# A change to a kernel

A Trainium2 kernel in raw Bass. Each change is traced through the code before it is run; then its result is given, and at the end why.

## The inputs

The reference program's inputs, by name, type and shape:

~~~text
x: float32 [32, 128, 128]
cond_1024: float32 [32, 128]
fside_Bx1x1024x16_0: float32 [32, 1, 128, 16]
itok_B_14_1018: int32 [32]
L0_cond_W_f: float32 [128, 128]
L0_cond_b_f: float32 [128]
L0_cond_W_i: float32 [128, 128]
L0_cond_b_i: float32 [128]
L0_cond_W_h: float32 [128, 128]
L0_cond_b_h: float32 [128]
L1_cond_W_router: float32 [8, 256]
L1_cond_router_bias: float32 [8]
L1_cond_s_w1: float32 [2, 256, 128]
L1_cond_s_w3: float32 [2, 256, 128]
L1_cond_s_w2: float32 [2, 128, 256]
L1_cond_r_w1: float32 [8, 128, 128]
L1_cond_r_w2: float32 [8, 128, 128]
L2_cond_W: float32 [128, 128]
L2_cond_fc_bias: float32 [128]
~~~

## The kernel

This version passes the check below.

~~~python
import concourse.bass as bass
from concourse import mybir
from contextlib import ExitStack
B, S, D = 32, 128, 128
R = 16
E = 8
SHARED = 2
GB = 4
N = GB * S
GROUPS = B // GB
PAD = S + 1
EPS = 1e-8
KEEP = 0.8
BIG = 3.0e38
SU = SHARED * 2
NH = 6
WF, WI, WH = 0, 1, 2
W1, W3, WR = 0, SU, 2 * SU
UPS = 2 * SU + E
X_CHUNKS = ((0, 1), (1, 2), (2, 3), (3, GROUPS))
COND, BIASES, ROUTER, ROUTE_BIAS, INDEX, RANK = 0, B, B + 4, B + 4 + 2 * E, B + 4 + 3 * E, B + 6 + 3 * E
SMALL = RANK + E
GATE_STEPS = 23
SETUP_STEPS = 8
def build(nc, xT, small_in, vT, uD, itok, gatesT, s1T, s3T, s2T, r1T, r2T, wlT, c_eye, outT):
    F32, F32R, I32 = mybir.dt.float32, mybir.dt.float32r, mybir.dt.int32
    ALU, ACT, AX = mybir.AluOpType, mybir.ActivationFunctionType, mybir.AxisListType
    gate_dram = nc.dram_tensor("gate_dram", [GROUPS, E, N], F32, kind="Internal").ap()
    with ExitStack() as ctx:
        def sb(name, shape, dt=F32):
            return ctx.enter_context(nc.sbuf_tensor(name, shape, dt))
        def sem(name):
            return ctx.enter_context(nc.semaphore(name))
        w_gate = sb("w_gate", [128, 3, 128])
        w_raw = sb("w_raw", [128, UPS, 128])
        w_hi = sb("w_hi", [128, UPS, 128], F32R)
        w_lo = sb("w_lo", [128, UPS, 128], F32R)
        w_down = sb("w_down", [128, SU + E, 128])
        w_lin = sb("w_lin", [128, 128])
        small = sb("small", [128, SMALL])
        wr_raw = small[:, ROUTER:ROUTER + 2 * E].rearrange("p (h e) -> p h e", h=2)
        cond = small[:, COND:COND + B]
        biases = small[:, BIASES:BIASES + 4]
        route_bias = small[:, ROUTE_BIAS:ROUTE_BIAS + E]
        rank = small[:, RANK:RANK + E]
        index = small[:, INDEX:INDEX + 2]
        cond_weight = sb("cond_weight", [128, B, E])
        eye = sb("eye", [128, 128])
        eps_col = sb("eps_col", [128, 1])
        ones = sb("ones", [128, 128])
        scan_mask = sb("scan_mask", [128, GB * PAD])
        tok_i = sb("tok_i", [128, B], I32)
        tok_f = sb("tok_f", [128, B])
        keep = sb("keep", [128, B])
        all_zero = sb("all_zero", [128, B])
        hit_a = sb("hit_a", [128, B])
        hit_b = sb("hit_b", [128, B])
        gain = sb("gain", [128, B])
        bias2 = sb("bias2", [128, B])
        route_cond = sb("route_cond", [128, B * E])
        x_all = sb("x_all", [128, B * S])
        forget = sb("forget", [128, N])
        inp = sb("inp", [128, N])
        gate_sum = sb("gate_sum", [128, N])
        log_sum = sb("log_sum", [128, N])
        inv_sum = sb("inv_sum", [128, N])
        forget_norm = sb("forget_norm", [128, N])
        inp_cand = sb("inp_cand", [128, N])
        new_info = sb("new_info", [128, N])
        log_ret = sb("log_ret", [128, GB * PAD])
        log_cum = sb("log_cum", [128, GB * PAD])
        scaling = sb("scaling", [128, N])
        retained = sb("retained", [128, N])
        scaled = sb("scaled", [128, GB * PAD])
        scaled_cum = sb("scaled_cum", [128, GB * PAD])
        hidden = sb("hidden", [128, N])
        x1 = [sb(f"x1_{p}", [128, N]) for p in range(2)]
        x1_hi = [sb(f"x1_hi{p}", [128, N], F32R) for p in range(2)]
        x1_lo = [sb(f"x1_lo{p}", [128, N], F32R) for p in range(2)]
        logits = sb("logits", [128, GB * E])
        score = sb("score", [128, GB * E])
        t8 = {n: sb(n, [128, GB, E]) for n in
              ("biased", "top1", "ranked1", "one1", "rest", "top2", "ranked2", "one2", "chosen", "kept", "even",
               "gate_a")}
        t1 = {n: sb(n, [128, GB]) for n in
              ("max1", "first1", "max2", "first2", "denom", "denom_eps", "inv_denom", "valid", "gain_valid",
               "fallback")}
        gate_pad = sb("gate_pad", [128, 128])
        gate_T = sb("gate_T", [GB * E, 128])
        gates = [sb(f"gates{p}", [128, E * N]) for p in range(2)]
        silu = [sb(f"silu{p}", [128, N]) for p in range(2)]
        h_shared = sb("h_shared", [128, SU, N])
        h_gated = [sb(f"h_gated{p}", [128, N]) for p in range(NH)]
        x2 = sb("x2", [128, N])
        v_in = [sb(f"v_in{p}", [128, 128]) for p in range(2)]
        u_in = [sb(f"u_in{p}", [128, N]) for p in range(2)]
        w_eff = [sb(f"w_eff{p}", [128, N]) for p in range(2)]
        x3 = sb("x3", [128, N])
        out_sb = sb("out_sb", [128, N])
        bank = [ctx.enter_context(nc.psum_tensor(f"bank{i}", [128, N], F32)) for i in range(8)]
        ACC, ROUTE, LINEAR = bank[5], bank[6], bank[7]
        LOWRANK = bank[0]
        PAIRS = ((bank[1], bank[2]), (bank[3], bank[4]), (bank[0], bank[1]), (bank[2], bank[3]))
        GATE_BANKS = (bank[4], bank[0], bank[1])
        UP = (bank[2], bank[3], bank[4], bank[0], bank[1], bank[2], bank[3], bank[4])
        wg_loaded, small_loaded, consts_loaded = sem("wg_loaded"), sem("small_loaded"), sem("consts_loaded")
        s1_loaded, s3_loaded, r1_loaded = sem("s1_loaded"), sem("s3_loaded"), sem("r1_loaded")
        down_loaded = sem("down_loaded")
        x_loaded = [sem(f"x{c}_loaded") for c in range(len(X_CHUNKS))]
        v_loaded = [sem(f"v_loaded{p}") for p in range(2)]
        u_loaded = [sem(f"u_loaded{p}") for p in range(2)]
        gate_stored = sem("gate_stored")
        gates_loaded = [[sem(f"gates_loaded{p}{h}") for h in range(2)] for p in range(2)]
        out_stored = sem("out_stored")
        pool_ready, pads_ready = sem("pool_ready"), sem("pads_ready")
        keep_ready, kept_counted = sem("keep_ready"), sem("kept_counted")
        setup_step, cond_routed, route_cond_ready = sem("setup_step"), sem("cond_routed"), sem("route_cond_ready")
        shared_split, routed_split = sem("shared_split"), sem("routed_split")
        gates_mm = sem("gates_mm")
        forget_ready, inp_ready, inp_cand_ready = sem("forget_ready"), sem("inp_ready"), sem("inp_cand_ready")
        gate_sum_ready, log_sum_ready, inv_sum_ready = sem("gate_sum_ready"), sem("log_sum_ready"), sem("inv_sum_ready")
        forget_norm_ready, new_info_ready = sem("forget_norm_ready"), sem("new_info_ready")
        log_ret_ready, log_cum_ready = sem("log_ret_ready"), sem("log_cum_ready")
        scaling_ready, retained_ready = sem("scaling_ready"), sem("retained_ready")
        scaled_ready, scaled_cum_ready, hidden_ready = sem("scaled_ready"), sem("scaled_cum_ready"), sem("hidden_ready")
        x1_ready, x1_hi_ready, x1_lo_ready = sem("x1_ready"), sem("x1_hi_ready"), sem("x1_lo_ready")
        route_mm, logits_ready, score_ready = sem("route_mm"), sem("logits_ready"), sem("score_ready")
        gate_step, gates_T_mm, gates_T_ready = sem("gate_step"), sem("gates_T_mm"), sem("gates_T_ready")
        shared_mm, silu_ready, h_shared_ready = sem("shared_mm"), sem("silu_ready"), sem("h_shared_ready")
        expert_mm, gelu_ready, h_gated_ready, down_mm = sem("expert_mm"), sem("gelu_ready"), sem("h_gated_ready"), sem("down_mm")
        x2_ready = sem("x2_ready")
        lowrank_mm, w_eff_ready, linear_mm = sem("lowrank_mm"), sem("w_eff_ready"), sem("linear_mm")
        act2_ready, x3_ready, out_ready = sem("act2_ready"), sem("x3_ready"), sem("out_ready")
        block = ctx.enter_context(nc.Block())
        def cols(g):
            return slice(g * N, (g + 1) * N)
        def seq(t):
            return t[:].rearrange("p (b s) -> p b s", b=GB)
        @block.sync
        def _(sp):
            def load_x(c):
                a, b = X_CHUNKS[c]
                sp.dma_start(x_all[:, a * N:b * N], xT[:, a * N:b * N]).then_inc(x_loaded[c], 16)
            def load_lowrank(g):
                if g >= 2:
                    sp.wait_ge(lowrank_mm, g - 1)
                sp.dma_start(v_in[g % 2][0:GB * R], vT[:, g * D:(g + 1) * D]).then_inc(v_loaded[g % 2], 16)
                sp.dma_start(u_in[g % 2][0:GB * R], uD[:, cols(g)]).then_inc(u_loaded[g % 2], 16)
            def spread_gates(g):
                sp.wait_ge(gates_T_ready, g + 1)
                sp.dma_start(gate_dram[g].rearrange("e (b t) -> b e t", b=GB), gate_T[:]).then_inc(gate_stored, 16)
                sp.wait_ge(gate_stored, 16 * (g + 1))
                if g >= 2:
                    sp.wait_ge(h_gated_ready, E * (g - 1))
                for h in range(2):
                    half = gate_dram[g, h * E // 2:(h + 1) * E // 2].rearrange("e t -> (e t)")
                    sp.dma_start(gates[g % 2][:, h * E * N // 2:(h + 1) * E * N // 2],
                                 half.partition_broadcast(128)).then_inc(gates_loaded[g % 2][h], 16)
            def store(g):
                sp.wait_ge(out_ready, g + 1)
                sp.dma_start(outT[:, cols(g)], out_sb[:]).then_inc(out_stored, 16)
            load_x(0)
            load_x(1)
            sp.dma_start(w_raw[:, W1:W3, :], s1T).then_inc(s1_loaded, 16)
            sp.dma_start(w_raw[:, W3:WR, :], s3T).then_inc(s3_loaded, 16)
            sp.wait_ge(pool_ready, 3)
            load_lowrank(0)
            sp.dma_start(w_lin[:], wlT).then_inc(consts_loaded, 16)
            sp.dma_start(w_raw[:, WR:UPS, :], r1T).then_inc(r1_loaded, 16)
            sp.dma_start(eye[:], c_eye).then_inc(consts_loaded, 16)
            sp.dma_start(w_down[:, 0:SU], s2T).then_inc(down_loaded, 16)
            sp.dma_start(w_down[:, SU:], r2T).then_inc(down_loaded, 16)
            load_x(2)
            load_lowrank(1)
            load_x(3)
            spread_gates(0)
            load_lowrank(2)
            spread_gates(1)
            for g in range(2, GROUPS):
                store(g - 2)
                if g + 1 < GROUPS:
                    load_lowrank(g + 1)
                spread_gates(g)
            store(GROUPS - 2)
            store(GROUPS - 1)
            sp.wait_ge(out_stored, 16 * GROUPS)
        @block.scalar
        def _(act):
            def load_table(name):
                nc.scalar.preload_act_table_set(name)
            def sigmoids(g):
                act.wait_ge(gates_mm, 3 * g + 1)
                if g >= 1:
                    act.wait_ge(forget_norm_ready, g)
                nc.scalar.activation(forget[:], GATE_BANKS[0][:], ACT.Sigmoid, bias=biases[:, 0:1])\
                    .then_inc(forget_ready, 1)
                act.wait_ge(gates_mm, 3 * g + 2)
                if g >= 1:
                    act.wait_ge(inp_cand_ready, g)
                nc.scalar.activation(inp[:], GATE_BANKS[1][:], ACT.Sigmoid, bias=biases[:, 1:2]).then_inc(inp_ready, 1)
            def inverses(g):
                act.wait_ge(gate_sum_ready, g + 1)
                nc.scalar.activation(log_sum[:], gate_sum[:], ACT.Ln, bias=eps_col[:, 0:1]).then_inc(log_sum_ready, 1)
                act.wait_ge(log_sum_ready, g + 1)
                if g >= 1:
                    act.wait_ge(new_info_ready, g)
                nc.scalar.activation(inv_sum[:], log_sum[:], ACT.Exp, scale=-1.0).then_inc(inv_sum_ready, 1)
            def retentions(g):
                act.wait_ge(forget_norm_ready, g + 1)
                nc.scalar.activation(seq(log_ret)[:, :, 1:PAD], seq(forget_norm), ACT.Ln, bias=eps_col[:, 0:1])\
                    .then_inc(log_ret_ready, 1)
            def scalings(g):
                act.wait_ge(log_cum_ready, g + 1)
                if g >= 1:
                    act.wait_ge(scaled_ready, g)
                for j in range(GB):
                    last = nc.scalar.activation(scaling[:, j * S:(j + 1) * S], log_cum[:, j * PAD:j * PAD + S], ACT.Exp,
                                                scale=-1.0, bias=log_cum[:, j * PAD + S:(j + 1) * PAD])
                last.then_inc(scaling_ready, 1)
                if g >= 1:
                    act.wait_ge(hidden_ready, g)
                nc.scalar.activation(seq(retained), seq(log_cum)[:, :, 1:PAD], ACT.Exp).then_inc(retained_ready, 1)
            def scores(g):
                act.wait_ge(logits_ready, g + 1)
                nc.scalar.activation(score[:], logits[:], ACT.Sigmoid).then_inc(score_ready, 1)
            def split_x1(g):
                act.wait_ge(x1_ready, g + 1)
                nc.scalar.activation(x1_hi[g % 2][:], x1[g % 2][:], ACT.Copy).then_inc(x1_hi_ready, 1)
            def silus(g):
                for s in range(SU):
                    k = SU * g + s
                    act.wait_ge(shared_mm, k + 1)
                    if k >= 2:
                        act.wait_ge(h_shared_ready, k - 1)
                    nc.scalar.activation(silu[s % 2][:], PAIRS[s][0][:], ACT.Silu).then_inc(silu_ready, 1)
            def gelu(g, e):
                act.wait_ge(expert_mm, E * g + e + 1)
                nc.scalar.activation(UP[e][:], UP[e][:], ACT.Gelu).then_inc(gelu_ready, 1)
            def linear(g):
                act.wait_ge(linear_mm, g + 1)
                if g == 0:
                    act.wait_ge(setup_step, SETUP_STEPS)
                for j in range(GB):
                    last = nc.scalar.activation(LINEAR[:, j * S:(j + 1) * S], LINEAR[:, j * S:(j + 1) * S], ACT.Gelu,
                                                bias=bias2[:, GB * g + j:GB * g + j + 1])
                last.then_inc(act2_ready, 1)
            def output(g):
                act.wait_ge(x3_ready, g + 1)
                if g >= 1:
                    act.wait_ge(out_stored, 16 * g)
                for j in range(GB):
                    last = nc.scalar.activation(out_sb[:, j * S:(j + 1) * S], x3[:, j * S:(j + 1) * S], ACT.Copy,
                                                scale=gain[:, GB * g + j:GB * g + j + 1])
                last.then_inc(out_ready, 1)
            load_table("sigmoid_and_others")
            act.dma_start(w_gate[:], gatesT).then_inc(wg_loaded, 16)
            act.dma_start(small[:], small_in).then_inc(small_loaded, 16)
            act.dma_start(tok_i[:], itok.partition_broadcast(128)).then_inc(small_loaded, 16)
            act.wait_ge(small_loaded, 32)
            act.wait_ge(pads_ready, 4)
            sigmoids(0)
            load_table("natural_log_exp_and_others")
            inverses(0)
            retentions(0)
            scalings(0)
            load_table("sigmoid_and_others")
            sigmoids(1)
            scores(0)
            for g in range(GROUPS):
                nxt = g + 1 < GROUPS
                if g == 1:
                    load_table("sigmoid_and_others")
                    scores(1)
                if g >= 1 and nxt:
                    load_table("natural_log_exp_and_others")
                    inverses(g + 1)
                    if g >= 2:
                        output(g - 2)
                    retentions(g + 1)
                    scalings(g + 1)
                elif g >= 2:
                    output(g - 2)
                load_table("silu_and_others")
                silus(g)
                if g == 0:
                    load_table("natural_log_exp_and_others")
                    inverses(1)
                    retentions(1)
                    scalings(1)
                elif nxt:
                    split_x1(g + 1)
                if nxt:
                    load_table("sigmoid_and_others")
                    if g >= 1:
                        scores(g + 1)
                    if g + 2 < GROUPS:
                        sigmoids(g + 2)
                load_table("gelu_and_others")
                for e in range(E):
                    gelu(g, e)
                    if e == 1 and g >= 1:
                        linear(g - 1)
                    if e == 3 and g == 0:
                        split_x1(1)
            output(GROUPS - 2)
            linear(GROUPS - 1)
            output(GROUPS - 1)
        @block.gpsimd
        def _(pool):
            nc.gpsimd.memset(ones[:], 1.0).then_inc(pool_ready, 1)
            for p in range(2):
                nc.gpsimd.memset(v_in[p][:], 0.0)
                last = nc.gpsimd.memset(u_in[p][:], 0.0)
                last.then_inc(pool_ready, 1)
            nc.gpsimd.memset(gate_pad[:], 0.0).then_inc(pool_ready, 1)
            def new_infos(g):
                pool.wait_ge(inv_sum_ready, g + 1)
                pool.wait_ge(inp_cand_ready, g + 1)
                nc.gpsimd.tensor_tensor(new_info[:], inp_cand[:], inv_sum[:], ALU.mult).then_inc(new_info_ready, 1)
            def scale(g):
                pool.wait_ge(scaling_ready, g + 1)
                pool.wait_ge(new_info_ready, g + 1)
                pool.wait_ge(scaled_cum_ready, g)
                nc.gpsimd.tensor_tensor(seq(scaled)[:, :, 1:PAD], seq(scaling), seq(new_info), ALU.mult)\
                    .then_inc(scaled_ready, 1)
            def split_x1(g):
                pool.wait_ge(x1_hi_ready, g + 1)
                nc.gpsimd.tensor_tensor(x1_lo[g % 2][:], x1[g % 2][:], x1_hi[g % 2][:].bitcast(F32), ALU.subtract)\
                    .then_inc(x1_lo_ready, 1)
            def gate_total(g):
                pool.wait_ge(forget_ready, g + 1)
                pool.wait_ge(inp_ready, g + 1)
                pool.wait_ge(log_sum_ready, g)
                nc.gpsimd.tensor_tensor(gate_sum[:], forget[:], inp[:], ALU.add).then_inc(gate_sum_ready, 1)
            gate_total(1)
            for g in range(GROUPS - 1):
                new_infos(g + 1)
                scale(g + 1)
                split_x1(g + 1)
                if g + 2 < GROUPS:
                    gate_total(g + 2)
        @block.vector
        def _(dve):
            tt = nc.vector.tensor_tensor
            def normalize(g):
                dve.wait_ge(inv_sum_ready, g + 1)
                if g >= 1:
                    dve.wait_ge(log_ret_ready, g)
                tt(forget_norm[:], forget[:], inv_sum[:], ALU.mult).then_inc(forget_norm_ready, 1)
            def retention(g):
                dve.wait_ge(log_ret_ready, g + 1)
                if g >= 1:
                    dve.wait_ge(retained_ready, g)
                nc.vector.tensor_tensor_scan(log_cum[:], scan_mask[:], log_ret[:], 0.0, ALU.mult, ALU.add)\
                    .then_inc(log_cum_ready, 1)
            def scaled_sum(g):
                dve.wait_ge(scaled_ready, g + 1)
                nc.vector.tensor_tensor_scan(scaled_cum[:], scan_mask[:], scaled[:], 0.0, ALU.mult, ALU.add)\
                    .then_inc(scaled_cum_ready, 1)
            def hidden_state(g):
                dve.wait_ge(scaled_cum_ready, g + 1)
                dve.wait_ge(retained_ready, g + 1)
                for j in range(GB):
                    last = nc.vector.scalar_tensor_tensor(
                        hidden[:, j * S:(j + 1) * S], retained[:, j * S:(j + 1) * S], cond[:, GB * g + j:GB * g + j + 1],
                        scaled_cum[:, j * PAD + 1:(j + 1) * PAD], ALU.mult, ALU.add)
                last.then_inc(hidden_ready, 1)
            def residual1(g):
                dve.wait_ge(hidden_ready, g + 1)
                tt(x1[g % 2][:], hidden[:], x_all[:, cols(g)], ALU.add).then_inc(x1_ready, 1)
            def candidates(g):
                dve.wait_ge(gates_mm, 3 * g + 3)
                dve.wait_ge(inp_ready, g + 1)
                if g >= 1:
                    dve.wait_ge(new_info_ready, g)
                nc.vector.scalar_tensor_tensor(inp_cand[:], GATE_BANKS[2][:], biases[:, 2:3], inp[:], ALU.add, ALU.mult)\
                    .then_inc(inp_cand_ready, 1)
            def route_logits(g):
                dve.wait_ge(route_mm, g + 1)
                if g >= 1:
                    dve.wait_ge(score_ready, g)
                tt(logits[:], ROUTE[:, 0:GB * E], route_cond[:, g * GB * E:(g + 1) * GB * E], ALU.add)\
                    .then_inc(logits_ready, 1)
            sc = score[:].rearrange("p (b e) -> p b e", b=GB)
            gate_out = gate_pad[:, 0:GB * E].rearrange("p (b e) -> p b e", b=GB)
            def wide(t):
                return t[:].unsqueeze(2).to_broadcast([128, GB, E])
            def per_expert(t):
                return t.unsqueeze(1).to_broadcast([128, GB, E])
            def gate_link(g, done):
                def link(ins, wait=True):
                    nonlocal done
                    ins.then_inc(gate_step, 1)
                    done += 1
                    if wait:
                        dve.wait_ge(gate_step, GATE_STEPS * g + done)
                return link
            def mark_top(link, a, src):
                link(nc.vector.tensor_reduce(t1["max" + a][:], t8[src][:], AX.X, ALU.max))
                link(tt(t8["top" + a][:], t8[src][:], wide(t1["max" + a]), ALU.is_equal))
            def mark_first(link, a):
                link(tt(t8["ranked" + a][:], t8["top" + a][:], per_expert(rank), ALU.mult))
                link(nc.vector.tensor_reduce(t1["first" + a][:], t8["ranked" + a][:], AX.X, ALU.max))
                link(tt(t8["one" + a][:], t8["ranked" + a][:], wide(t1["first" + a]), ALU.is_equal))
            def top_first(g):
                link = gate_link(g, 0)
                dve.wait_ge(score_ready, g + 1)
                if g >= 1:
                    dve.wait_ge(gates_T_mm, g)
                link(tt(t8["biased"][:], sc, per_expert(route_bias), ALU.add))
                mark_top(link, "1", "biased")
            def one_first(g):
                mark_first(gate_link(g, 3), "1")
            def top_second(g):
                link = gate_link(g, 6)
                link(nc.vector.scalar_tensor_tensor(t8["rest"][:], t8["one1"][:], -BIG, t8["biased"][:],
                                                    ALU.mult, ALU.add))
                mark_top(link, "2", "rest")
            def one_second(g):
                mark_first(gate_link(g, 9), "2")
            def chosen_sum(g):
                link = gate_link(g, 12)
                link(tt(t8["chosen"][:], t8["one1"][:], t8["one2"][:], ALU.add))
                link(tt(t8["kept"][:], t8["chosen"][:], sc, ALU.mult))
                link(nc.vector.tensor_reduce(t1["denom"][:], t8["kept"][:], AX.X, ALU.add))
            def chosen_inverse(g):
                link = gate_link(g, 15)
                link(nc.vector.tensor_scalar(t1["denom_eps"][:], t1["denom"][:], 1e-9, None, ALU.add), wait=False)
                link(nc.vector.tensor_scalar(t1["valid"][:], t1["denom"][:], 1e-9, None, ALU.is_gt))
                link(nc.vector.reciprocal(t1["inv_denom"][:], t1["denom_eps"][:]), wait=False)
                link(nc.vector.tensor_scalar(t1["fallback"][:], t1["valid"][:], -0.5, 0.5, ALU.mult, ALU.add))
            def chosen_gates(g):
                link = gate_link(g, 19)
                link(tt(t1["gain_valid"][:], t1["inv_denom"][:], t1["valid"][:], ALU.mult), wait=False)
                link(tt(t8["even"][:], t8["chosen"][:], wide(t1["fallback"]), ALU.mult))
                link(tt(t8["gate_a"][:], t8["kept"][:], wide(t1["gain_valid"]), ALU.mult))
                link(tt(gate_out, t8["gate_a"][:], t8["even"][:], ALU.add), wait=False)
            def gates_out(g):
                dve.wait_ge(gates_T_mm, g + 1)
                if g >= 1:
                    dve.wait_ge(gate_stored, 16 * g)
                nc.vector.tensor_copy(gate_T[:], ROUTE[0:GB * E, 128:256]).then_inc(gates_T_ready, 1)
            def shared(g, s):
                k = SU * g + s
                dve.wait_ge(silu_ready, k + 1)
                nc.vector.scalar_tensor_tensor(h_shared[:, s, :], silu[s % 2][:], 1.0 / SHARED, PAIRS[s][1][:],
                                               ALU.mult, ALU.mult).then_inc(h_shared_ready, 1)
            def expert(g, e):
                k = E * g + e
                dve.wait_ge(gelu_ready, k + 1)
                if e % (E // 2) == 0:
                    dve.wait_ge(gates_loaded[g % 2][e // (E // 2)], 16 * (g // 2 + 1))
                if k >= NH:
                    dve.wait_ge(down_mm, k - NH + 1)
                tt(h_gated[k % NH][:], UP[e][:], gates[g % 2][:, e * N:(e + 1) * N], ALU.mult).then_inc(h_gated_ready, 1)
            def residual2(g):
                dve.wait_ge(down_mm, E * (g + 1))
                if g >= 1:
                    dve.wait_ge(linear_mm, g)
                nc.vector.scalar_tensor_tensor(x2[:], ACC[:], 1.0 / 4, x1[g % 2][:], ALU.mult, ALU.add)\
                    .then_inc(x2_ready, 1)
            def effective(g):
                dve.wait_ge(lowrank_mm, g + 1)
                if g == 0:
                    dve.wait_ge(consts_loaded, 32)
                if g >= 2:
                    dve.wait_ge(linear_mm, g - 1)
                nc.vector.scalar_tensor_tensor(seq(w_eff[g % 2]), seq(LOWRANK), 1.0 / (D * R),
                                               w_lin[:].unsqueeze(1).to_broadcast([128, GB, 128]), ALU.mult, ALU.add)\
                    .then_inc(w_eff_ready, 1)
            def residual3(g):
                dve.wait_ge(act2_ready, g + 1)
                dve.wait_ge(x2_ready, g + 1)
                if g >= 1:
                    dve.wait_ge(out_ready, g)
                tt(x3[:], LINEAR[:], x2[:], ALU.add).then_inc(x3_ready, 1)
            setup = [0]
            def link(ins):
                setup[0] += 1
                ins.then_inc(setup_step, 1)
                dve.wait_ge(setup_step, setup[0])
            nc.vector.memset(eps_col[:], EPS).then_inc(pads_ready, 1)
            nc.vector.memset(seq(log_ret)[:, :, 0:1], 0.0).then_inc(pads_ready, 1)
            nc.vector.memset(seq(scaled)[:, :, 0:1], 0.0).then_inc(pads_ready, 1)
            link(nc.vector.memset(scan_mask[:], 1.0))
            nc.vector.memset(seq(scan_mask)[:, :, 0:1], 0.0).then_inc(pads_ready, 1)
            dve.wait_ge(pads_ready, 4)
            dve.wait_ge(small_loaded, 32)
            tt(cond_weight[:], cond.unsqueeze(2).to_broadcast([128, B, E]),
               wr_raw[:, 1, :].unsqueeze(1).to_broadcast([128, B, E]), ALU.mult).then_inc(keep_ready, 1)
            nc.vector.tensor_scalar(keep[:], cond, KEEP, None, ALU.is_lt).then_inc(keep_ready, 1)
            link(nc.vector.tensor_copy(tok_f[:], tok_i[:]))
            nc.vector.tensor_scalar(hit_a[:], tok_f[:], index[:, 0:1], None, ALU.is_equal)
            link(nc.vector.tensor_scalar(hit_b[:], tok_f[:], index[:, 1:2], None, ALU.is_equal))
            link(tt(hit_a[:], hit_a[:], hit_b[:], ALU.add))
            link(nc.vector.tensor_scalar(bias2[:], cond, biases[:, 3:4], None, ALU.add))
            dve.wait_ge(forget_ready, 1)
            dve.wait_ge(inp_ready, 1)
            tt(gate_sum[:], forget[:], inp[:], ALU.add).then_inc(gate_sum_ready, 1)
            candidates(0)
            dve.wait_ge(kept_counted, 1)
            link(nc.vector.tensor_scalar(all_zero[:], bank[3][:, 0:B], 0.0, None, ALU.is_equal))
            link(tt(hit_b[:], all_zero[:], hit_a[:], ALU.mult))
            link(tt(gain[:], hit_b[:], keep[:], ALU.max))
            nc.vector.tensor_scalar(gain[:], gain[:], 1.0, None, ALU.add).then_inc(keep_ready, 1)
            dve.wait_ge(keep_ready, 3)
            assert setup[0] == SETUP_STEPS, setup
            dve.wait_ge(cond_routed, 1)
            nc.vector.tensor_copy(route_cond[:], bank[2][:, 0:B * E]).then_inc(route_cond_ready, 1)
            dve.wait_ge(route_cond_ready, 1)
            dve.wait_ge(s1_loaded, 16)
            dve.wait_ge(s3_loaded, 16)
            nc.vector.tensor_copy(w_hi[:, W1:WR, :], w_raw[:, W1:WR, :]).then_inc(shared_split, 1)
            normalize(0)
            dve.wait_ge(inp_cand_ready, 1)
            tt(new_info[:], inp_cand[:], inv_sum[:], ALU.mult).then_inc(new_info_ready, 1)
            retention(0)
            dve.wait_ge(shared_split, 1)
            tt(w_lo[:, W1:WR, :], w_raw[:, W1:WR, :], w_hi[:, W1:WR, :].bitcast(F32), ALU.subtract)\
                .then_inc(shared_split, 1)
            dve.wait_ge(scaling_ready, 1)
            dve.wait_ge(new_info_ready, 1)
            tt(seq(scaled)[:, :, 1:PAD], seq(scaling), seq(new_info), ALU.mult).then_inc(scaled_ready, 1)
            scaled_sum(0)
            hidden_state(0)
            residual1(0)
            dve.wait_ge(x1_ready, 1)
            nc.vector.tensor_copy(x1_hi[0][:], x1[0][:]).then_inc(x1_hi_ready, 1)
            dve.wait_ge(x1_hi_ready, 1)
            tt(x1_lo[0][:], x1[0][:], x1_hi[0][:].bitcast(F32), ALU.subtract).then_inc(x1_lo_ready, 1)
            route_logits(0)
            candidates(1)
            effective(0)
            dve.wait_ge(r1_loaded, 16)
            nc.vector.tensor_copy(w_hi[:, WR:UPS, :], w_raw[:, WR:UPS, :]).then_inc(routed_split, 1)
            dve.wait_ge(routed_split, 1)
            tt(w_lo[:, WR:UPS, :], w_raw[:, WR:UPS, :], w_hi[:, WR:UPS, :].bitcast(F32), ALU.subtract)\
                .then_inc(routed_split, 1)
            def first_step():
                top_first(0)
                one_first(0)
                shared(0, 0)
                top_second(0)
                one_second(0)
                shared(0, 1)
                chosen_sum(0)
                shared(0, 2)
                chosen_inverse(0)
                chosen_gates(0)
                shared(0, 3)
                gates_out(0)
                normalize(1)
                retention(1)
                scaled_sum(1)
                hidden_state(1)
                residual1(1)
                candidates(2)
                for e in range(E):
                    expert(0, e)
                    if e == 5:
                        route_logits(1)
            def second_gates():
                top_first(1)
                normalize(2)
                one_first(1)
                top_second(1)
                retention(2)
                residual2(0)
                effective(1)
                one_second(1)
                chosen_sum(1)
                chosen_inverse(1)
                chosen_gates(1)
                gates_out(1)
            def step(g):
                nxt = g + 1 < GROUPS
                if g == 1:
                    second_gates()
                else:
                    if nxt:
                        normalize(g + 1)
                        retention(g + 1)
                    residual2(g - 1)
                    effective(g)
                shared(g, 0)
                if nxt:
                    scaled_sum(g + 1)
                shared(g, 1)
                if nxt:
                    hidden_state(g + 1)
                    residual1(g + 1)
                shared(g, 2)
                shared(g, 3)
                if nxt:
                    route_logits(g + 1)
                    top_first(g + 1)
                    one_first(g + 1)
                if g + 2 < GROUPS:
                    candidates(g + 2)
                expert(g, 0)
                if nxt:
                    top_second(g + 1)
                expert(g, 1)
                if nxt:
                    one_second(g + 1)
                expert(g, 2)
                if nxt:
                    chosen_sum(g + 1)
                expert(g, 3)
                residual3(g - 1)
                if nxt:
                    chosen_inverse(g + 1)
                expert(g, 4)
                if nxt:
                    chosen_gates(g + 1)
                expert(g, 5)
                if nxt:
                    gates_out(g + 1)
                expert(g, 6)
                expert(g, 7)
            first_step()
            for g in range(1, GROUPS):
                step(g)
            residual2(GROUPS - 1)
            residual3(GROUPS - 1)
        @block.tensor
        def _(pe):
            def split_product(out, w, g):
                hi, lo = x1_hi[g % 2][:], x1_lo[g % 2][:]
                nc.tensor.matmul(out, w_hi[:, w, :], hi, start=True, stop=False)
                nc.tensor.matmul(out, w_lo[:, w, :], hi, start=False, stop=False)
                return nc.tensor.matmul(out, w_hi[:, w, :], lo, start=False, stop=True)
            def keep_clock(n):
                for _ in range(n):
                    nc.tensor.matmul(LINEAR[:, 0:128], ones[:], ones[:], start=True, stop=True)
            def gate_waits(g, n):
                if g == 1:
                    pe.wait_ge((forget_ready, inp_ready, inp_cand_ready)[n], 1)
                elif g >= 2 and n == 0:
                    pe.wait_ge(h_shared_ready, SU * (g - 2) + 2)
                elif g >= 2 and n == 1:
                    pe.wait_ge(silu_ready, SU * (g - 2) + 3)
                elif g >= 2:
                    pe.wait_ge(h_shared_ready, SU * (g - 2) + 3)
            def gates_pre(g):
                starts = [a for a, _ in X_CHUNKS]
                if g in starts:
                    pe.wait_ge(x_loaded[starts.index(g)], 16)
                for n in (WF, WI, WH):
                    gate_waits(g, n)
                    nc.tensor.matmul(GATE_BANKS[n][:], w_gate[:, n, :], x_all[:, cols(g)], start=True, stop=True)\
                        .then_inc(gates_mm, 1)
            def lowrank(g):
                pe.wait_ge(v_loaded[g % 2], 16 * (g // 2 + 1))
                pe.wait_ge(u_loaded[g % 2], 16 * (g // 2 + 1))
                if g == 0:
                    pe.wait_ge(inp_ready, 2)
                else:
                    pe.wait_ge(h_gated_ready, E * (g - 1) + 4)
                nc.tensor.matmul(LOWRANK[:], v_in[g % 2][:], u_in[g % 2][:], start=True, stop=True)\
                    .then_inc(lowrank_mm, 1)
            def shared_up(g, s):
                if g == 0 and s == 0:
                    pe.wait_ge(shared_split, 2)
                    pe.wait_ge(x1_lo_ready, 1)
                elif s == 0:
                    pe.wait_ge(x1_lo_ready, g + 1)
                if s == 0:
                    pe.wait_ge(*((inp_cand_ready, 2) if g == 0 else (h_gated_ready, E * (g - 1) + 5)))
                elif s == 1:
                    pe.wait_ge(*((setup_step, SETUP_STEPS - 2) if g == 0 else (h_gated_ready, E * (g - 1) + 7)))
                elif s == 2:
                    pe.wait_ge(w_eff_ready, g + 1)
                else:
                    pe.wait_ge(h_shared_ready, SU * g + 1)
                split_product(PAIRS[s][0][:], W1 + s, g)
                if s == 0:
                    pe.wait_ge(*((route_cond_ready, 1) if g == 0 else (h_gated_ready, E * (g - 1) + 6)))
                elif s == 1:
                    pe.wait_ge(*((forget_ready, 2) if g == 0 else (h_gated_ready, E * (g - 1) + 8)))
                elif s == 2:
                    pe.wait_ge(silu_ready, SU * g + 1)
                else:
                    pe.wait_ge(silu_ready, SU * g + 2)
                split_product(PAIRS[s][1][:], W3 + s, g).then_inc(shared_mm, 1)
            def shared_down(g, s):
                if g == 0 and s == 0:
                    pe.wait_ge(down_loaded, 32)
                if g >= 1 and s == 0:
                    pe.wait_ge(x2_ready, g)
                pe.wait_ge(h_shared_ready, SU * g + s + 1)
                nc.tensor.matmul(ACC[:], w_down[:, s, :], h_shared[:, s, :], start=(s == 0), stop=False)
            def route(g):
                pe.wait_ge(x1_ready, g + 1)
                if g >= 1:
                    pe.wait_ge(gates_T_ready, g)
                for j in range(GB):
                    last = nc.tensor.matmul(ROUTE[:, j * E:(j + 1) * E], x1[g % 2][:, j * S:(j + 1) * S], wr_raw[:, 0, :],
                                            start=True, stop=True)
                last.then_inc(route_mm, 1)
            def transpose_gates(g):
                pe.wait_ge(gate_step, GATE_STEPS * (g + 1))
                if g == 0:
                    pe.wait_ge(consts_loaded, 32)
                nc.tensor.matmul(ROUTE[:, 128:256], gate_pad[:], eye[:], start=True, stop=True).then_inc(gates_T_mm, 1)
            def up(g, e):
                if g == 0 and e == 0:
                    pe.wait_ge(routed_split, 2)
                last_group = g + 2 >= GROUPS
                if e == 0:
                    pe.wait_ge(silu_ready, SU * g + 4)
                elif e == 1:
                    pe.wait_ge(h_shared_ready, SU * g + 4)
                elif e == 2:
                    pe.wait_ge(*((h_shared_ready, SU * g + 2) if last_group else (forget_ready, g + 3)))
                elif e == 3:
                    pe.wait_ge(*((silu_ready, SU * g + 3) if last_group else (inp_ready, g + 3)))
                elif e == 4:
                    pe.wait_ge(*((h_shared_ready, SU * g + 3) if last_group else (inp_cand_ready, g + 3)))
                else:
                    pe.wait_ge(h_gated_ready, E * g + e - 4)
                split_product(UP[e][:], WR + e, g).then_inc(expert_mm, 1)
            def expert_down(g, e):
                k = E * g + e
                pe.wait_ge(h_gated_ready, k + 1)
                nc.tensor.matmul(ACC[:], w_down[:, SU + e, :], h_gated[k % NH][:], start=False, stop=(e == E - 1))\
                    .then_inc(down_mm, 1)
            def linear(g):
                pe.wait_ge(x2_ready, g + 1)
                pe.wait_ge(w_eff_ready, g + 1)
                if g >= 1:
                    pe.wait_ge(x3_ready, g)
                for j in range(GB):
                    last = nc.tensor.matmul(LINEAR[:, j * S:(j + 1) * S], w_eff[g % 2][:, j * S:(j + 1) * S],
                                            x2[:, j * S:(j + 1) * S], start=True, stop=True)
                last.then_inc(linear_mm, 1)
            def step(g):
                nxt = g + 1 < GROUPS
                if g >= 1:
                    lowrank(g)
                shared_up(g, 0)
                shared_up(g, 1)
                if g >= 1:
                    linear(g - 1)
                if g == 1:
                    transpose_gates(1)
                shared_up(g, 2)
                shared_up(g, 3)
                shared_down(g, 0)
                if g >= 1 and nxt:
                    route(g + 1)
                if g == 0:
                    transpose_gates(0)
                shared_down(g, 1)
                if g + 2 < GROUPS:
                    gates_pre(g + 2)
                shared_down(g, 2)
                shared_down(g, 3)
                for e in range(5):
                    up(g, e)
                for e in range(E):
                    expert_down(g, e)
                    if e + 5 < E:
                        up(g, e + 5)
                    if e == 3 and g == 0:
                        route(1)
                    if e == 5 and g >= 1 and nxt:
                        transpose_gates(g + 1)
            pe.wait_ge(pool_ready, 1)
            keep_clock(11)
            pe.wait_ge(wg_loaded, 16)
            gates_pre(0)
            pe.wait_ge(keep_ready, 2)
            nc.tensor.matmul(bank[3][:, 0:B], ones[:], keep[:], start=True, stop=True).then_inc(kept_counted, 1)
            nc.tensor.matmul(bank[2][:, 0:B * E], ones[:], cond_weight[:].rearrange("p b e -> p (b e)"),
                             start=True, stop=True).then_inc(cond_routed, 1)
            gates_pre(1)
            pe.wait_ge(pool_ready, 4)
            keep_clock(4)
            pe.wait_ge(log_cum_ready, 1)
            keep_clock(10)
            pe.wait_ge(scaled_ready, 1)
            keep_clock(10)
            route(0)
            lowrank(0)
            for g in range(GROUPS):
                step(g)
            keep_clock(4)
            linear(GROUPS - 1)
_OUT = (D, B * S)
def kernel(x, cond_1024, fside_Bx1x1024x16_0, itok_B_14_1018, L0_cond_W_f, L0_cond_b_f, L0_cond_W_i, L0_cond_b_i,
           L0_cond_W_h, L0_cond_b_h, L1_cond_W_router, L1_cond_router_bias, L1_cond_s_w1, L1_cond_s_w3, L1_cond_s_w2,
           L1_cond_r_w1, L1_cond_r_w2, L2_cond_W, L2_cond_fc_bias):
    import numpy as np
    import concourse.bacc as bacc
    from concourse.bass_utils import run_bass_kernel_spmd
    def lay(a, *axes):
        a = np.asarray(a)
        return np.ascontiguousarray(a.transpose(*axes) if axes else a)
    fside = np.asarray(fside_Bx1x1024x16_0)
    s_w1, s_w3, s_w2 = (np.asarray(a) for a in (L1_cond_s_w1, L1_cond_s_w3, L1_cond_s_w2))
    f = np.float32
    k = np.arange(128)
    sides = lay(fside[:, 0].reshape(GROUPS, GB, D, R), 1, 3, 0, 2)
    diagonal = np.zeros((GB, R, GROUPS, GB, D), f)
    for b in range(GB):
        diagonal[b, :, :, b, :] = sides[b]
    arrays = {
        "xT": lay(np.asarray(x).reshape(B * S, D), 1, 0),
        "small": np.concatenate([
            lay(cond_1024, 1, 0),
            np.stack([np.asarray(a) for a in (L0_cond_b_f, L0_cond_b_i, L0_cond_b_h, L2_cond_fc_bias)], 1),
            lay(np.asarray(L1_cond_W_router).reshape(E, 2, D), 2, 1, 0).reshape(D, 2 * E),
            np.broadcast_to(np.asarray(L1_cond_router_bias), (128, E)),
            np.stack([k, k - D], 1).astype(f),
            np.broadcast_to((E - np.arange(E)).astype(f), (128, E))], 1),
        "vT": sides.reshape(GB * R, GROUPS * D),
        "uD": diagonal.reshape(GB * R, GROUPS * N),
        "itok": lay(itok_B_14_1018),
        "gatesT": lay(np.stack([np.asarray(a) for a in (L0_cond_W_f, L0_cond_W_i, L0_cond_W_h)]), 2, 0, 1),
        "s1T": lay(s_w1.reshape(SU, 128, D), 2, 0, 1),
        "s3T": lay(s_w3.reshape(SU, 128, D), 2, 0, 1),
        "s2T": lay(s_w2.reshape(SHARED, D, 2, 128), 3, 0, 2, 1).reshape(128, SU, D),
        "r1T": lay(L1_cond_r_w1, 2, 0, 1),
        "r2T": lay(L1_cond_r_w2, 2, 0, 1),
        "wlT": lay(L2_cond_W, 1, 0),
        "c_eye": np.eye(128, dtype=f),
    }
    nc = bacc.Bacc("TRN2", target_bir_lowering=False, num_devices=1)
    args = [nc.dram_tensor(f"in_{n}", a.shape, mybir.dt.from_np(a.dtype), kind="ExternalInput").ap()
            for n, a in arrays.items()]
    out = nc.dram_tensor("out_T", _OUT, mybir.dt.float32, kind="ExternalOutput").ap()
    build(nc, *args, out)
    r = run_bass_kernel_spmd(nc, [{f"in_{n}": a for n, a in arrays.items()}], core_ids=[0])
    outT = r.results[0]["out_T"]
    return np.ascontiguousarray(np.asarray(outT).reshape(D, B, S).transpose(1, 2, 0))
~~~

## The check

Each version is built for the chip and then run in the instruction-level simulator with its race detector on. The run must end, and the outputs must be finite and agree with the reference within bounds. A version can fail by a data race, a semaphore race, a deadlock, NaN or inf, wrong values, a read of memory that it has not written, or a refusal by the build. The simulator fills memory that was never written with NaN and refuses most reads of bytes that still belong to an earlier tile.

## Change 1, to the kernel above

~~~diff
--- before.py
+++ after.py
@@ -14,6 +14,7 @@
 BIG = 3.0e38
 SU = SHARED * 2
 NH = 6
+HALF = N // 2
 WF, WI, WH = 0, 1, 2
 W1, W3, WR = 0, SU, 2 * SU
 UPS = 2 * SU + E
@@ -96,6 +97,7 @@
         u_in = [sb(f"u_in{p}", [128, N]) for p in range(2)]
         w_eff = [sb(f"w_eff{p}", [128, N]) for p in range(2)]
         x3 = sb("x3", [128, N])
+        x2_gain = sb("x2_gain", [128, N])
         out_sb = sb("out_sb", [128, N])
         bank = [ctx.enter_context(nc.psum_tensor(f"bank{i}", [128, N], F32)) for i in range(8)]
         ACC, ROUTE, LINEAR = bank[5], bank[6], bank[7]
@@ -131,6 +133,8 @@
         x2_ready = sem("x2_ready")
         lowrank_mm, w_eff_ready, linear_mm = sem("lowrank_mm"), sem("w_eff_ready"), sem("linear_mm")
         act2_ready, x3_ready, out_ready = sem("act2_ready"), sem("x3_ready"), sem("out_ready")
+        last_x2_ready, last_linear_mm, last_act2_ready = sem("last_x2_ready"), sem("last_linear_mm"), sem("last_act2_ready")
+        x2_gain_ready, last_out_ready = sem("x2_gain_ready"), sem("last_out_ready")
         block = ctx.enter_context(nc.Block())
         def cols(g):
             return slice(g * N, (g + 1) * N)
@@ -182,8 +186,11 @@
                     load_lowrank(g + 1)
                 spread_gates(g)
             store(GROUPS - 2)
-            store(GROUPS - 1)
-            sp.wait_ge(out_stored, 16 * GROUPS)
+            for h in range(2):
+                sp.wait_ge(last_out_ready, h + 1)
+                start = (GROUPS - 1) * N + h * HALF
+                sp.dma_start(outT[:, start:start + HALF], x3[:, h * HALF:(h + 1) * HALF]).then_inc(out_stored, 16)
+            sp.wait_ge(out_stored, 16 * (GROUPS + 1))
         @block.scalar
         def _(act):
             def load_table(name):
@@ -303,8 +310,11 @@
                     if e == 3 and g == 0:
                         split_x1(1)
             output(GROUPS - 2)
-            linear(GROUPS - 1)
-            output(GROUPS - 1)
+            for j in range(GB):
+                act.wait_ge(last_linear_mm, j // 2 + 1)
+                column = GB * (GROUPS - 1) + j
+                nc.scalar.activation(LINEAR[:, j * S:(j + 1) * S], LINEAR[:, j * S:(j + 1) * S], ACT.Gelu,
+                                     bias=bias2[:, column:column + 1]).then_inc(last_act2_ready, 1)
         @block.gpsimd
         def _(pool):
             nc.gpsimd.memset(ones[:], 1.0).then_inc(pool_ready, 1)
@@ -621,8 +631,26 @@
             first_step()
             for g in range(1, GROUPS):
                 step(g)
-            residual2(GROUPS - 1)
-            residual3(GROUPS - 1)
+            last = GROUPS - 1
+            dve.wait_ge(down_mm, E * GROUPS)
+            dve.wait_ge(linear_mm, last)
+            for h in range(2):
+                half = slice(h * HALF, (h + 1) * HALF)
+                nc.vector.scalar_tensor_tensor(x2[:, half], ACC[:, half], 1.0 / 4, x1[last % 2][:, half], ALU.mult, ALU.add)\
+                    .then_inc(last_x2_ready, 1)
+            for j in range(GB):
+                dve.wait_ge(last_x2_ready, j // 2 + 1)
+                nc.vector.tensor_scalar(x2_gain[:, j * S:(j + 1) * S], x2[:, j * S:(j + 1) * S],
+                                        gain[:, GB * last + j:GB * last + j + 1], None, ALU.mult).then_inc(x2_gain_ready, 1)
+            dve.wait_ge(out_ready, last)
+            for j in range(GB):
+                dve.wait_ge(last_act2_ready, j + 1)
+                dve.wait_ge(x2_gain_ready, j + 1)
+                done = nc.vector.scalar_tensor_tensor(x3[:, j * S:(j + 1) * S], LINEAR[:, j * S:(j + 1) * S],
+                                                      gain[:, GB * last + j:GB * last + j + 1],
+                                                      x2_gain[:, j * S:(j + 1) * S], ALU.mult, ALU.add)
+                if j % 2:
+                    done.then_inc(last_out_ready, 1)
         @block.tensor
         def _(pe):
             def split_product(out, w, g):
@@ -785,8 +813,15 @@
             lowrank(0)
             for g in range(GROUPS):
                 step(g)
-            keep_clock(4)
-            linear(GROUPS - 1)
+            pe.wait_ge(x3_ready, GROUPS - 1)
+            keep_clock(1)
+            last = GROUPS - 1
+            for j in range(GB):
+                pe.wait_ge(last_x2_ready, j // 2 + 1)
+                done = nc.tensor.matmul(LINEAR[:, j * S:(j + 1) * S], w_eff[last % 2][:, j * S:(j + 1) * S],
+                                        x2[:, j * S:(j + 1) * S], start=True, stop=True)
+                if j % 2:
+                    done.then_inc(last_linear_mm, 1)
 _OUT = (D, B * S)
 def kernel(x, cond_1024, fside_Bx1x1024x16_0, itok_B_14_1018, L0_cond_W_f, L0_cond_b_f, L0_cond_W_i, L0_cond_b_i,
            L0_cond_W_h, L0_cond_b_h, L1_cond_W_router, L1_cond_router_bias, L1_cond_s_w1, L1_cond_s_w3, L1_cond_s_w2,
~~~

### Trace

1. Hunks in order.
- `HALF = N // 2`: 256 columns.
- New SBUF tensor `x2_gain`, [128, 512] F32.
- Five new semaphores: `last_x2_ready`, `last_linear_mm`, `last_act2_ready`, `x2_gain_ready`, `last_out_ready`.
- Sync: `store(GROUPS - 1)` becomes two half stores out of `x3`, and the final wait becomes `16 * (GROUPS + 1)`.
- Scalar: `linear(7)` and `output(7)` become four Gelus in place on `LINEAR` (bank[7]), each with its own increment.
- Vector: `residual2(7)` and `residual3(7)` become two half writes of `x2`, four of `x2_gain` and four of `x3`, the last reading `LINEAR`.
- Tensor: four clock matmuls become one behind `x3_ready`, and `linear(7)` is issued in halves.

2. Names and space. GROUPS = 8, so `last` is 7. In the vector and tensor blocks `last` and `done` are locals of the outer function. `hidden_state`, `route` and `linear` assign their own `last`, and `gate_link` takes `done` as a parameter. Nothing is shadowed harmfully. The SBUF tensors of the printed code come to about 170 KiB per partition before the change. With 2 KiB more this is far below the roughly 208 KiB usable.

3. Arithmetic. The old result was gain * (gelu + x2). The new one is LINEAR * gain + x2 * gain, with columns `GB * last + j` = 28..31. That is the same value up to rounding. `gain` is written by Vector, which passed `dve.wait_ge(keep_ready, 3)` long before. `bias2` was covered on Scalar by the `setup_step` wait in `linear(0)`.

4. Operands. `scalar_tensor_tensor` for `x3` takes `LINEAR` from PSUM, `x2_gain` from SBUF and a pointer scalar. That is one PSUM tensor input, which is allowed. `tensor_scalar` reads SBUF only. All start at partition 0, so there is no quadrant mismatch. The half stores read SBUF and write columns 3584..3839 and 3840..4095 of `outT`.

5. `x2` on Vector. Could the half write overwrite data still in use? `dve.wait_ge(linear_mm, last)` asks for 7, and `linear(0)`..`linear(6)` give 7, so the matmuls that read the old `x2` are done. `residual3(6)` read it before expert(7, 4), and `down_mm` at 64 comes after Tensor's wait for `h_gated_ready` 64, which Vector's later expert(7, 7) raises, so that read is done too. `down_mm` at 64 covers ACC. `x2_gain` j = 0, 1 wait for `last_x2_ready` 1, and j = 2, 3 for 2. The counts match the writes.

6. `x3`. Is `output(6)` still reading it when the new values are written? `dve.wait_ge(out_ready, last)` needs 7, and `output(0)`..`output(6)` give exactly 7. `output(6)` stands before the new Gelu loop on Scalar and waits only for `x3_ready` 7 and `out_stored` 96, that is stores 0..5. Both arrive without the tail, so there is no cycle.

7. Stores. `last_out_ready` rises after j = 1 and j = 3. `out_stored` gets 7 full stores plus 2 halves, 9 * 16 = 144, and the wait is 16 * 9. Several DMAs share the semaphore, but only the total is awaited at the end. The earlier threshold of 96 comes before the halves can be issued, since they depend on `out_ready` 7.

8. Tensor's first tail write. `pe.wait_ge(x3_ready, GROUPS - 1)` asks for 7, reached by `residual3(6)`, the last reader of the previous `LINEAR`. The single `keep_clock` matmul writes columns 0:128, and matmul j = 0 overwrites them later on the same queue. `w_eff[1]` for group 7: `shared_up(7, 2)` already waited for `w_eff_ready` 8. All of this is ordered.

9. Now `LINEAR` inside the tail. Size: [128, 512] F32 is 2048 bytes per partition, one whole bank, on all four quadrants. Is each engine's access ordered against the others' accesses to that bank?
- Tensor j = 0, 1 wait for `last_x2_ready` 1, and j = 1 raises `last_linear_mm` to 1. Tensor j = 2, 3 wait only for `last_x2_ready` 2.
- Scalar j = 0 waits for `last_linear_mm` >= 1, then reads and writes columns 0:128 of bank[7].
- Nothing makes Tensor j = 2 wait for Scalar j = 0, and Scalar j = 0 does not wait for `last_linear_mm` 2.

By columns they are disjoint (256:384 against 0:128), so no element is lost by overlap in bytes. By bank they coincide.

10. Does timing keep them apart? Vector issues both halves of `x2` back to back, before any `x2_gain` work. The second half needs some hundreds of nanoseconds. By the time matmul j = 1 has finished, `last_x2_ready` is 2 or nearly so. Tensor then starts j = 2 just as Scalar is released for j = 0. The two are meant to overlap, and that is the evident point of the halves.

11. The Trainium skill's PSUM page says that the hardware neither arbitrates nor stalls two engines on one bank and quadrant: it raises a collision error, with disjoint columns of the bank included, and it tells the author to guard by bank and not by address. So the pair in step 9 is a bank conflict.

12. The same question for Scalar and Vector. Scalar's Gelu j = 0 raises `last_act2_ready` to 1. Vector's j = 0 then reads `LINEAR` 0:128 while Scalar goes on to j = 1 in the same bank, writing 128:256. Vector waits for `j + 1` only, so j = 0..2 all leave a later Gelu running. Vector j = 0 may also meet Tensor j = 3. These are further unordered pairs on bank[7].

13. How the removed lines stood. `linear(g)` on Tensor incremented only after all four matmuls, Scalar's only after all four Gelus, and `residual3` read after that. Thus bank[7] passed whole from Tensor to Scalar to Vector. The new tail removes exactly that handover.

14. `start=True` on j = 2 clears the written bits of the whole bank, but columns 0:256 get no later accumulating matmul, so their values stand. Gelu's table is still the active one, since `output(6)` uses only Copy.

15. Weighing. No hang, legality fault, unwritten read or wrong formula follows from the lines. What stands is Tensor's j = 2 against Scalar's j = 0 on bank[7], met first, and then Scalar against Vector. The doubt is whether the detector judges by bank or only by bytes; by bytes the tail is clean. The forecast is a race report on the `LINEAR` bank.

Verdict before the run: it fails with a data race (chance of passing: 36 in 100).

### Result

The version failed with a data race.

~~~text
PsumBankConflict: PSUM bank conflict (core 0): Activation READ(bank7) and the earlier PE WRITE(bank7) both use PSUM bank 7, partitions 0-31, and nothing orders them: the earlier instruction is PE instruction #622 and engine Activation is only synchronized with PE instructions through #620.
Prior Instruction I-2729 :  PE Matmult wait:S[last_x2_ready]>=2 out=[dt.float32@bank7_set+384:[[512, 128], [1, 128]]] in=[dt.float32@x2_set+384:[[512, 128], [1, 128]], dt.float32@w_eff1_set+384:[[512, 128], [1, 128]]] start_tensor_calc=True stop_tensor_calc=True tile_size=(128, 128) tile_position=(0, 0)  update:S[last_linear_mm]++1
Current Instruction I-685 : ACT Activation wait:S[last_linear_mm]>=1 out=[dt.float32@bank7_set:[[512, 128], [1, 128]]] in=[dt.float32@bank7_set:[[512, 128], [1, 128]], dt.float32@bias2_set+28:[[32, 128], [1, 1]], 1, 0] func=ActivationFunctionType.Gelu  update:S[last_act2_ready]++1
~~~

## Trying a fix

Steps 9 and 11 found this. `Matmult` #622, writing at column 384, is j = 3, behind `last_x2_ready` 2; `Activation` j = 0 waits `last_linear_mm` 1, so knows only #620, j = 1. Step 12's Scalar–Vector pairs need separating too: one free bank per j does both, keeping the halves overlapped.

~~~diff
--- before.py
+++ after.py
@@ -103,4 +103,5 @@
         ACC, ROUTE, LINEAR = bank[5], bank[6], bank[7]
         LOWRANK = bank[0]
+        TAIL = (bank[0], bank[1], bank[2], bank[3])
         PAIRS = ((bank[1], bank[2]), (bank[3], bank[4]), (bank[0], bank[1]), (bank[2], bank[3]))
         GATE_BANKS = (bank[4], bank[0], bank[1])
@@ -314,5 +315,5 @@
                 act.wait_ge(last_linear_mm, j // 2 + 1)
                 column = GB * (GROUPS - 1) + j
-                nc.scalar.activation(LINEAR[:, j * S:(j + 1) * S], LINEAR[:, j * S:(j + 1) * S], ACT.Gelu,
+                nc.scalar.activation(TAIL[j][:, j * S:(j + 1) * S], TAIL[j][:, j * S:(j + 1) * S], ACT.Gelu,
                                      bias=bias2[:, column:column + 1]).then_inc(last_act2_ready, 1)
         @block.gpsimd
@@ -647,5 +648,5 @@
                 dve.wait_ge(last_act2_ready, j + 1)
                 dve.wait_ge(x2_gain_ready, j + 1)
-                done = nc.vector.scalar_tensor_tensor(x3[:, j * S:(j + 1) * S], LINEAR[:, j * S:(j + 1) * S],
+                done = nc.vector.scalar_tensor_tensor(x3[:, j * S:(j + 1) * S], TAIL[j][:, j * S:(j + 1) * S],
                                                       gain[:, GB * last + j:GB * last + j + 1],
                                                       x2_gain[:, j * S:(j + 1) * S], ALU.mult, ALU.add)
@@ -819,5 +820,5 @@
             for j in range(GB):
                 pe.wait_ge(last_x2_ready, j // 2 + 1)
-                done = nc.tensor.matmul(LINEAR[:, j * S:(j + 1) * S], w_eff[last % 2][:, j * S:(j + 1) * S],
+                done = nc.tensor.matmul(TAIL[j][:, j * S:(j + 1) * S], w_eff[last % 2][:, j * S:(j + 1) * S],
                                         x2[:, j * S:(j + 1) * S], start=True, stop=True)
                 if j % 2:
~~~

Within each bank, `last_linear_mm` hands the matmul to Gelu and `last_act2_ready` hands Gelu to Vector; other j use other banks. Reusing banks 0 to 3 is the new risk, but Tensor has already waited for `h_gated_ready` 64, after every expert read. The clock matmul keeps bank 7 behind `x3_ready` 7. Counts and SBUF space stay unchanged. Only a fault hidden in the half stores or semaphores remains a doubt. Chance of passing: 93 in 100.

The patched version passed the check.

The patched version passed, which confirms that one bank per j orders the tail under the check; it was not run on a chip. The patch cures the fault: `TAIL[j]` goes whole from Tensor to Scalar to Vector. It adds no wait and gives up no overlap of the halves, only the use of one bank for the tail. The four hunks were tested only together.

## Why change 1 failed

The deciding rule is the Trainium skill's on PSUM: engines are kept apart by bank and quadrant, not by address. `LINEAR` is one whole bank on all four quadrants. Before the change, a single increment after all four matmuls, and another after all four Gelus, passed it on whole.

A chip would be harmed when the accesses overlap in time: that page reports a collision error, with mostly wrong reads and dropped writes, even at disjoint columns. This kernel on a chip: not run.

The trace in hindsight. The forecast was right. Step 9 decided it: "Nothing makes Tensor j = 2 wait for Scalar j = 0". Step 15 is false in "Tensor's j = 2 against Scalar's j = 0 on bank[7], met first": the reported Tensor instruction is j = 3; j = 2, starting at column 256, is equally unordered but not the pair named. Step 10's timing, "2 or nearly so", is a guess, and the verdict does not need it. The result settles step 15's doubt: the detector judges by bank. Step 12's Scalar and Vector pairs on bank 7 were not reported; the code bears them out, and the patched version lacks them because each j has its own bank.

To carry over. When a whole-bank handover between Tensor, Scalar and Vector is split into column slices with earlier increments, check that no two engines can then be in the same PSUM bank and quadrant at the same time, because disjoint columns do not separate them.
